# A change to a kernel

A Trainium2 kernel in raw Bass. Each change is traced through the code before it is run; then its result is given, and at the end why.

## The inputs

From the reference program:

~~~python
kernel_name = 'mk_cond_resid_d1_seqx_r2_44c137'
~~~

The reference program's inputs, by name, type and shape:

~~~text
x: float32 [8, 512, 512]
cond_64: float32 [8, 64]
L0_cond_wt: float32 [8, 512]
L0_cond_wg: float32 [8, 64]
L0_cond_w_gate: float32 [8, 512, 256]
L0_cond_w_up: float32 [8, 512, 256]
L0_cond_w_down: float32 [8, 256, 512]
L0_cond_sw_gate: float32 [512, 512]
L0_cond_sw_up: float32 [512, 512]
L0_cond_sw_down: float32 [512, 512]
~~~

## The kernel

This version passes the check below. Parts that the changes do not touch are left out, as marked.

~~~python
import concourse.bass as bass
from concourse import mybir
from contextlib import ExitStack
P = 128
T, H, NE, M, SM, G = 4096, 512, 8, 256, 512, 64
KH = H // P
KM = M // P
KS = SM // P
TOPK = 2
GT = 512
NG = T // GT
TPG = GT // P
NC = T // P
EARLY = 3
U = 4
TILES = -(-(T * TOPK // P + NE - 1) // U) * U
SLOPE = 0.01
SG, SU, SD, FIRST_E = 0, 1, 2, 3
CHUNKS = FIRST_E + 2 * NE
GU_PART = KH * 2 * M
DN_PART = KM * H
E_SIZE = 2 * (GU_PART + DN_PART)
STEP_CHUNKS = [[2], [3], [4], [5], [7], [], [8], [9], [12, 13], [14], [15], [16]]
DOWN_CHUNKS = [[6], [10, 11], [17, 18]]
LOADS = [[5, 6, 7, 8], [9, 10, 11, 12, 13], [14, 15, 16, 17, 18]]
STAGES = 3
HOTS_STEP = 5
C_ID, C_TRI, C_IOTA, C_REV, C_SCAN, C_TOK, C_W = 0, 128, 256, 384, 392, 648, 680
def moe_kernel(nc, x, xT, wtT, wgT, condT, w_gate, w_up, w_down, sw_gate, sw_up, sw_down, consts, out):
    F32, F32R, F16, BF16, I32 = (mybir.dt.float32, mybir.dt.float32r, mybir.dt.float16, mybir.dt.bfloat16,
                                 mybir.dt.int32)
    ALU, ACT, AX = mybir.AluOpType, mybir.ActivationFunctionType, mybir.AxisListType
    xT_v = xT.rearrange("(k p) t -> p k t", p=P)
    wtT_v = wtT.rearrange("(k p) e -> p k e", p=P)
    ctx = ExitStack()
    with ctx:
        def sb(name, shape, dt=F32):
            return ctx.enter_context(nc.sbuf_tensor(name, shape, dt))
        def under(name, shape, dt):
            with nc.sbuf_tensor(name, shape, dt) as t:
                return t
        def sem(name):
            return ctx.enter_context(nc.semaphore(name))
        def sems(name, n):
            return [sem(f"{name}{i}") for i in range(n)]
        WIDE = EARLY
        X_TURN = 1
        assert U == KH
        YW = 2 * TPG
        YB = 4
        slot_rows = nc.dram_tensor("slot_rows", (TILES * P, H), F32, kind="Internal").ap()
# ... lines 52 to 56 left out
        def gu_part(e, part):
            at = e * E_SIZE + part * GU_PART
            return wexp16[:, at:at + GU_PART]
        def dn_part(e, part):
            at = e * E_SIZE + 2 * GU_PART + part * DN_PART
            return wexp16[:, at:at + DN_PART]
# ... lines 63 to 77 left out
        squares = sb("squares", [P, CHUNKS + 1])
        sq_all = sb("sq_all", [P, CHUNKS + 1])
        half_exp = sb("half_exp", [P, CHUNKS + 1], I32)
        scale = sb("scale", [P, CHUNKS + 1])
        inv = sb("inv", [P, CHUNKS + 1])
        x_squares = sb("x_squares", [P, NG])
        inv_sh = sb("inv_sh", [P, 2])
        inv_gu = sb("inv_gu", [P, TILES])
        inv_dn = sb("inv_dn", [P, TILES])
        h_sq = sb("h_sq", [P, U])
        h_exp = sb("h_exp", [P, U], I32)
        h_scale = sb("h_scale", [P, U])
        h_inv = sb("h_inv", [P, U])
        y_scale = sb("y_scale", [P, U])
        X = CHUNKS
        acc = sb("acc", [P, EARLY * TPG, H])
# ... lines 94 to 99 left out
        gs_t = sb("gs_t", [P, 1024])
        gs = gs_t[:, :].rearrange("p (b t) -> p b t", b=2)
        ge = gs_t[:, 0:512].rearrange("p (b t) -> p b t", b=2)
        lt = gs_t[0:NE, :].rearrange("p (b t) -> p b t", b=2)
        ht_early = under("ht_early", [P, 2, KS, GT], F32R)
        htx = sb("htx", [P, 2 * KS * GT])
        xhl_late = htx[:, 0:2048].bitcast(F16).rearrange("p (s k t) -> p s k t", s=2, k=KH)
        xa_late = htx[:, 2048:4096].rearrange("p (k t) -> p k t", k=KH)
        area1 = sb("area1", [P, 2048])
        area2 = sb("area2", [P, 2048])
        xg = area1[:, :].rearrange("p (b h) -> p b h", b=U)
        z = area1[:, :].rearrange("p (b h) -> p b h", b=TPG)
        ysb = area2[:, :].rearrange("p (b h) -> p b h", b=U)
        yg = wexp[:, 4096:4096 + YB * TOPK * H].rearrange("p (b k h) -> p b k h", b=YB, k=TOPK)
        def flat(v):
            return v.rearrange("p c h -> p (c h)")
        def stage(n):
            if n < 2:
                return flat(acc[:, n * TPG:(n + 1) * TPG, :])
            return (area1[:, :], area2[:, :], hot_t[:, 3 * E_SIZE // 2 - 2048:3 * E_SIZE // 2])[(n - 2) % STAGES]
        def x_router(g):
            at = 5 * E_SIZE // 2 + (g - 4) * KH * GT
            return (flat(xa), xb[:, :], htx[:, 0:2048], htx[:, 2048:4096])[g] if g < 4 else wexp[:, at:at + KH * GT]
        def squared(n):
            return [q for q in ((n + 1, n + 2) if n == SD else (n + 2,)) if q < CHUNKS]
        def early(g):
            return isinstance(g, int) and g < EARLY
        scr = wexp[:, 4 * E_SIZE // 2:5 * E_SIZE // 2]
        hot_t = wexp[:, 5 * E_SIZE // 2:]
# ... lines 129 to 133 left out
        def s3(i):
            return scr[:, i * 256:(i + 1) * 256].rearrange("p (c e) -> p c e", e=NE)
        logit, prob, keep, eq = s3(0), s3(1), s3(2), s3(3)
        hot1, hot2, rank, tmp = s3(4), s3(5), s3(6), s3(7)
# ... lines 138 to 143 left out
        member = sb("member", [P, NC, NE], BF16)
        tile_cmp = sb("tile_cmp", [P, TILES, NE])
        bank = [ctx.enter_context(nc.psum_tensor(f"bank{i}", [P, 512], F32)) for i in range(8)]
        ps_g, ps_u, ps_p = bank[0:2], bank[2:4], bank[4:8]
# ... lines 148 to 153 left out
        x_in = sem("x_in")
# ... lines 155 to 158 left out
        exp_in, exp_ok = sem("exp_in"), sem("exp_ok")
        member_ok, rank_mm, tokens_ok, route_ok = sem("member_ok"), sem("rank_mm"), sem("tokens_ok"), sem("route_ok")
        counts_ok, rows_ok, hots_ok, map_mm, map_ok = sem("counts_ok"), sem("rows_ok"), sem("hots_ok"), sem("map_mm"), sem("map_ok")
        xsq_act, xsq_dve, xsum_ok, xall_ok, xscale_ok = sem("xsq_act"), sem("xsq_dve"), sem("xsum_ok"), sem("xall_ok"), sem("xscale_ok")
        sq_ok, all_ok, scale_ok, hi_ok, lo_ok = sem("sq_ok"), sem("all_ok"), sem("scale_ok"), sem("hi_ok"), sem("lo_ok")
        xhi_ok, xlo_ok = sem("xhi_ok"), sem("xlo_ok")
        gu_mm, gs_ok, lg_ok, h_ok, hhi_ok, hlo_ok = (sem("gu_mm"), sem("gs_ok"), sem("lg_ok"), sem("h_ok"),
                                                     sem("hhi_ok"), sem("hlo_ok"))
        p_mm, p_ok = sem("p_mm"), sem("p_ok")
        eidx_ok, xg_in = sem("eidx_ok"), sems("xg_in", U)
        ex_tr, exhi_ok, exlo_ok, eg_mm, eg_ok, elg_ok, eh_ok = (sem("ex_tr"), sem("exhi_ok"), sem("exlo_ok"), sem("eg_mm"),
                                                                sem("eg_ok"), sem("elg_ok"), sem("eh_ok"))
        hsq_ok, hexp_ok, hscale_ok, hinv_ok, yscale_ok, hs_ok = (sem("hsq_ok"), sem("hexp_ok"), sem("hscale_ok"),
# ... lines 172 to 176 left out
        half_ok, comb_ok = sem("half_ok"), sem("comb_ok")
        z_in, z_out, old_out = sems("z_in", TPG), sems("z_out", TPG), sem("old_out")
        block = ctx.enter_context(nc.Block())
        order = list(range(1, NG)) + [0]
        def chunk_loads(n):
            st = stage(n)
            v = st.rearrange("p (k n) -> p k n", k=KH)
            if n < FIRST_E:
                return [(v, (sw_gate, sw_up, sw_down)[n].rearrange("(k p) n -> p k n", p=P))]
            e = (n - FIRST_E) // 2
            if (n - FIRST_E) % 2:
                return [(st[:, 0:DN_PART].rearrange("p (k n) -> p k n", k=KM), w_down[e].rearrange("(k p) n -> p k n", p=P))]
            return [(v[:, :, 0:M], w_gate[e].rearrange("(k p) n -> p k n", p=P)),
                    (v[:, :, M:2 * M], w_up[e].rearrange("(k p) n -> p k n", p=P))]
        def chunk_arrived(n):
            return 16 * sum(len(chunk_loads(i)) for i in range(n % 4, n + 1, 4))
        def chunk_parts(n):
            st = stage(n)
            if n in (SG, SU):
                return st, swgu[:, n, 0].rearrange("p k n -> p (k n)"), swgu[:, n, 1].rearrange("p k n -> p (k n)")
            if n == SD:
                return st, swd[:, 0].rearrange("p k n -> p (k n)"), swd[:, 1].rearrange("p k n -> p (k n)")
            e = (n - FIRST_E) // 2
            if (n - FIRST_E) % 2:
                return st[:, 0:DN_PART], dn_part(e, 0), dn_part(e, 1)
            return st, gu_part(e, 0), gu_part(e, 1)
        @block.sync
        def _(sp):
            def load_chunk(n):
                if n == 1 + STAGES:
                    sp.wait_ge(lt_mm, NG)
                    sp.wait_ge(xsq_act, NG // 2)
                    sp.wait_ge(xsq_dve, NG // 2)
                if n >= 2 + STAGES:
                    sp.wait_ge(hi_ok, n - STAGES + 1)
                    sp.wait_ge(lo_ok, n - STAGES + 1)
                for dst, src in chunk_loads(n):
                    sp.dma_start(dst, src).then_inc(ch_in[n % 4], 16)
            sp.dma_start(wt_sb[:, :, :], wtT_v).then_inc(wt_in, 16)
            for j, g in enumerate(order):
                sp.dma_start(x_router(g).rearrange("p (k t) -> p k t", k=KH), xT_v[:, :, g * GT:(g + 1) * GT]
                             ).then_inc(xt_in[g], 16)
# ... lines 219 to 228 left out
            load_chunk(FIRST_E + 1)
            sp.wait_ge(lo_ok, 2)
            sp.wait_ge(hi_ok, 2)
            for g in range(EARLY):
                if g < EARLY - 1:
                    sp.dma_start(acc[:, g * TPG:(g + 1) * TPG, :],
                                 x[g * GT:(g + 1) * GT, :].rearrange("(c p) h -> p c h", p=P)).then_inc(x_in, 16)
                sp.wait_ge(xhi_ok, g * KH + KH)
                sp.wait_ge(xlo_ok, g * KH + KH)
                if g < EARLY - 1:
                    sp.dma_start(xa, xT_v[:, :, (g + 1) * GT:(g + 2) * GT]).then_inc(xa_in, 16)
# ... lines 240 to 276 left out
        def _(pool):
            def times_token(k):
                pool.wait_ge(hots_ok, k + 1)
                nc.gpsimd.tensor_tensor(hot_v[k], hot_v[k], cst[:, C_TOK:C_TOK + NC].unsqueeze(2)
                                        .to_broadcast([P, NC, TILES]), ALU.mult).then_inc(tokens_ok, 1)
            def all_sum(n):
                pool.wait_ge(sq_ok, n + 1)
                nc.gpsimd.partition_all_reduce(sq_all[:, n:n + 1], squares[:, n:n + 1], P, bass.bass_isa.ReduceOp.add).then_inc(all_ok, 1)
            for n in (SG, SU):
                all_sum(n)
            pool.wait_ge(xsum_ok, 1)
            nc.gpsimd.partition_all_reduce(sq_all[:, X:X + 1], squares[:, X:X + 1], P, bass.bass_isa.ReduceOp.add).then_inc(xall_ok, 1)
            def sums(n):
                for q in squared(n):
                    pool.wait_ge(sq_ok, q)
                    nc.gpsimd.partition_all_reduce(sq_all[:, q:q + 1], squares[:, q:q + 1], P,
                                                   bass.bass_isa.ReduceOp.add).then_inc(all_ok, 1)
            for g in range(EARLY):
                for m in range(KS):
                    s = g * KS + m
                    pool.wait_ge(hhi_ok, s + 1)
                    nc.gpsimd.tensor_tensor(ht_early[:, 1, m, :], gs[:, m % 2, :], ht_early[:, 0, m, :], ALU.subtract
                                            ).then_inc(hlo_ok, 1)
                    for n in STEP_CHUNKS[s]:
                        sums(n)
                    if s == HOTS_STEP:
                        times_token(0)
                    if s == HOTS_STEP + 1:
                        times_token(1)
                for n in DOWN_CHUNKS[g]:
                    sums(n)
            def index_x(i, b):
                nc.gpsimd.tensor_copy(idx_e[:, b:b + 1], slot_tok[:, bass.ds(i, 1)]).then_inc(eidx_ok, 1)
            def gather_x(b):
                nc.gpsimd.indirect_dma_start(out=xg[:, b, :], out_offset=None, in_=x,
                                             in_offset=bass.IndirectOffsetOnAxis(ap=idx_e[:, b:b + 1], axis=0)
                                             ).then_inc(xg_in[b], 16)
            def turn_x(j, b):
                i = j * U + b
                pool.wait_ge(ex_tr, i - (U - 2))
                pool.wait_ge(eidx_ok, i + 1)
                index_x(i + 1, (b + 1) % U)
                gather_x(b)
            pool.wait_ge(map_ok, 1)
            index_x(0, 0)
            pool.wait_ge(hi_ok, CHUNKS - 1)
            pool.wait_ge(lo_ok, CHUNKS - 1)
            for b in range(U - 1):
                pool.wait_ge(eidx_ok, b + 1)
                index_x(b + 1, b + 1)
                gather_x(b)
            turn_x(0, U - 1)
            with pool.Fori(1, TILES // U - 1) as j:
                for b in range(U):
                    turn_x(j, b)
            for b in range(U - 1):
                turn_x(TILES // U - 1, b)
            pool.wait_ge(ex_tr, TILES - U)
            pool.wait_ge(eidx_ok, TILES)
            gather_x(U - 1)
            def index_y(c, b):
                nc.gpsimd.tensor_copy(idx_c[:, b, :], pos[:, :, bass.ds(c, 1)].rearrange("p k o -> p (k o)")).then_inc(cidx_ok, 1)
            def gather_y(n, b):
                for k in range(TOPK):
                    nc.gpsimd.indirect_dma_start(out=yg[:, b, k, :], out_offset=None, in_=slot_rows,
                                                 in_offset=bass.IndirectOffsetOnAxis(ap=idx_c[:, n:n + 1, k:k + 1]
                                                                                     .rearrange("p n k -> p (n k)"), axis=0)
                                                 ).then_inc(yg_in[b], 16)
            def turn_y(q, n, c_next):
                if not isinstance(q, int) or q >= YB:
                    pool.wait_ge(comb_ok, q - (YB - 1))
                pool.wait_ge(cidx_ok, q + 1)
                index_y(c_next, (n + 1) % YW)
                gather_y(n, n % YB)
            def wide_order(g, old):
                return [c for t in range(TPG) for c in (g * TPG + t, old + t)] + [g * TPG + TPG]
# ... lines 353 to 363 left out
            for q in range(q0, NC - 1):
                turn_y(q, q % YW, (EARLY + WIDE) * TPG + q - q0 + 1)
            pool.wait_ge(comb_ok, NC - YB)
            pool.wait_ge(cidx_ok, NC)
            gather_y((NC - 1) % YW, (NC - 1) % YB)
        @block.scalar
        def _(act):
            A, C = nc.scalar.activation, ACT.Copy
            def square(n):
                act.wait_ge(ch_in[n % 4], chunk_arrived(n))
                v, high, _ = chunk_parts(n)
                A(high.bitcast(BF16), v, ACT.Square, accum_out=squares[:, n:n + 1]).then_inc(sq_ok, 1)
            def high(n):
                v, hi, _ = chunk_parts(n)
                if n == SD:
                    act.wait_ge(ch_in[n % 4], chunk_arrived(n))
                    A(hi, v, C).then_inc(hi_ok, 1)
                else:
                    act.wait_ge(scale_ok, n + 1 - (n > SD))
                    A(hi, v, C, scale=scale[:, n:n + 1]).then_inc(hi_ok, 1)
            def squares_behind(n):
                for q in squared(n):
                    if q == FIRST_E + 8:
                        act.wait_ge(route_ok, 1)
                    if q == FIRST_E + 10:
                        act.wait_ge(map_mm, 1)
                    if q == CHUNKS - 1:
                        act.wait_ge(lo_ok, CHUNKS - 2)
                    square(q)
            for j in range(1, NG, 2):
                act.wait_ge(xt_in[order[j]], 16)
                if j > 1:
                    act.wait_ge(xsq_act, j // 2)
                A(dump[0], x_router(order[j]), ACT.Square, accum_out=x_squares[:, j:j + 1]).then_inc(xsq_act, 1)
                if j == 1:
                    act.wait_ge(cst_in, 48)
                    A(tri[:, :], cst[:, C_TRI:C_TRI + P], C)
                    A(ones[:, :], cst[:, C_TRI:C_TRI + P], C, bias=1.0, scale=0.0).then_inc(cast, 1)
                    square(SG)
                if j == 3:
# ... lines 404 to 407 left out
            def x_high(g):
                src, dst = (xa, xhl_early) if early(g) else (xa_late, xhl_late)
                if isinstance(g, int) and g == 0:
                    act.wait_ge(xscale_ok, 1)
                    act.wait_ge(lt_mm, order.index(1) + 1)
                else:
                    act.wait_ge(xa_in, g * 16)
                    act.wait_ge(gu_mm, g * KS)
                for k in range(KH):
                    A(dst[:, 0, k, :], src[:, k, :], C, scale=scale[:, X:X + 1]).then_inc(xhi_ok, 1)
            def shared_gate(s, b, first=False):
                act.wait_ge(gu_mm, s + 1)
                if not first:
                    act.wait_ge(hlo_ok, s - 1)
                A(gs[:, b, :], ps_g[b][:, :], C, scale=inv_sh[:, 0:1]).then_inc(gs_ok, 1)
            def h_high(s, m, ht):
                act.wait_ge(h_ok, s + 1)
                A(ht[:, 0, m, :], gs[:, m % 2, :], C).then_inc(hhi_ok, 1)
            x_high(0)
            act.wait_ge(exp_in, 1)
            A(prob, keep, ACT.Exp).then_inc(exp_ok, 1)
            for g in range(EARLY):
                for m in range(KS):
# ... lines 431 to 442 left out
            def x_high_e(i, b):
                act.wait_ge(ex_tr, i + 1)
                A(xts[:, b, 0, :], ps_x[b][:, :], C, scale=scale[:, X:X + 1]).then_inc(exhi_ok, 1)
            def gate_out(i, b, first=False):
                act.wait_ge(eg_mm, i + 1)
                if not first:
                    act.wait_ge(hsq_ok, i - 1)
                A(ge[:, b, :], ps_gu[b][:, 0:M], C, scale=inv_gu[:, bass.ds(i, 1)]).then_inc(eg_ok, 1)
            def h_square(i, b, b4):
                act.wait_ge(eh_ok, i + 1)
                A(ge[:, b, :], he[:, b, :], ACT.Square, accum_out=h_sq[:, b4:b4 + 1]).then_inc(hsq_ok, 1)
            def h_high_e(i, b):
                act.wait_ge(eh_tr, i + 1)
                A(hts[:, b, 0, :], ps_h[b][:, 0:M], C).then_inc(ehhi_ok, 1)
            def y_rows(i, b, b4, stored):
                act.wait_ge(ey_mm, i + 1)
                if stored is not None:
                    act.wait_ge(y_out[b4], stored)
                A(ysb[:, b4, :], ps_y[b][:, :], C, scale=y_scale[:, b4:b4 + 1]).then_inc(ey_ok, 1)
# ... lines 462 to 501 left out
        def _(dve):
            step = [0]
            def then(ins):
                step[0] += 1
                ins.then_inc(r_step, 1)
                dve.wait_ge(r_step, step[0])
            def bc(v):
                return v.unsqueeze(2).to_broadcast([P, NC, NE])
            V = nc.vector
            TWO23 = float(1 << 23)
            def power(sq, ex, sc, iv):
                then(V.tensor_scalar(ex, sq.bitcast(I32), 24, None, ALU.logical_shift_right))
                V.tensor_scalar(sc.bitcast(I32), ex, -TWO23, 204 * TWO23, ALU.mult, ALU.add)
                return V.tensor_scalar(iv.bitcast(I32), ex, TWO23, 50 * TWO23, ALU.mult, ALU.add)
            def chunk_scale(n):
                dve.wait_ge(all_ok, n + 1 - (n > SD))
                c = slice(n, n + 1)
                power(sq_all[:, c], half_exp[:, c], scale[:, c], inv[:, c]).then_inc(scale_ok, 1)
            def chunk_low(n):
                v, hi, lo = chunk_parts(n)
                dve.wait_ge(hi_ok, n + 1)
                if n == SD:
                    V.tensor_tensor(lo, v, hi, ALU.subtract).then_inc(lo_ok, 1)
                else:
                    V.scalar_tensor_tensor(lo, v, scale[:, n:n + 1], hi, ALU.mult, ALU.subtract).then_inc(lo_ok, 1)
            def x_scale():
                dve.wait_ge(xsq_act, NG // 2)
                dve.wait_ge(xsq_dve, NG // 2)
                V.tensor_reduce(squares[:, X:X + 1], x_squares[:, :], AX.X, ALU.add).then_inc(xsum_ok, 1)
                dve.wait_ge(xall_ok, 1)
                then(power(sq_all[:, X:X + 1], half_exp[:, X:X + 1], scale[:, X:X + 1], inv[:, X:X + 1]))
                V.tensor_scalar(inv_sh[:, :], inv[:, SG:SU + 1], inv[:, X:X + 1], None, ALU.mult).then_inc(xscale_ok, 1)
            for j, g in enumerate(order):
                if j % 2 == 0:
                    dve.wait_ge(xt_in[g], 16)
                    if j:
                        dve.wait_ge(xsq_dve, j // 2)
                    V.scalar_tensor_tensor(dump[1], x_router(g), 1.0, x_router(g), ALU.mult, ALU.mult,
# ... lines 540 to 549 left out
                V.tensor_scalar(lt[:, j % 2, :], ps_lt[j % 2][0:NE, :], bias_sb[:, g:g + 1], 0.5,
                                ALU.add, ALU.mult).then_inc(lt_ok, 1)
                if j == 1:
                    chunk_scale(SG)
# ... lines 554 to 556 left out
                if j == 5:
                    chunk_low(SU)
            def x_low(g):
                src, dst = (xa, xhl_early) if early(g) else (xa_late, xhl_late)
                for k in range(KH):
                    dve.wait_ge(xhi_ok, g * KH + (k + 1))
                    V.scalar_tensor_tensor(dst[:, 1, k, :], src[:, k, :], scale[:, X:X + 1], dst[:, 0, k, :],
                                           ALU.mult, ALU.subtract).then_inc(xlo_ok, 1)
            mx, den, m1, m2, r1, r2, wsum = (small[:, i] for i in range(7))
            dve.wait_ge(log_tr, NG)
            then(V.tensor_copy(logit, ps_log[:, 0:NC * NE].rearrange("p (c e) -> p c e", e=NE)))
            then(V.tensor_reduce(mx, logit, AX.X, ALU.max))
            V.tensor_tensor(keep, logit, bc(mx), ALU.subtract).then_inc(exp_in, 1)
            x_low(0)
            dve.wait_ge(exp_ok, 1)
            then(V.tensor_reduce(den, prob, AX.X, ALU.add))
            then(V.reciprocal(den, den))
            then(V.tensor_tensor(prob, prob, bc(den), ALU.mult))
            rev = cst[:, C_REV:C_REV + NE].unsqueeze(1).to_broadcast([P, NC, NE])
            then(V.tensor_reduce(m1, prob, AX.X, ALU.max))
            then(V.tensor_tensor(eq, prob, bc(m1), ALU.is_equal))
            then(V.tensor_tensor(eq, eq, rev, ALU.mult))
            then(V.tensor_reduce(r1, eq, AX.X, ALU.max))
            then(V.tensor_tensor(hot1, rev, bc(r1), ALU.is_equal))
            then(V.scalar_tensor_tensor(keep, hot1, -2.0, prob, ALU.mult, ALU.add))
            then(V.tensor_reduce(m2, keep, AX.X, ALU.max))
            then(V.tensor_tensor(eq, keep, bc(m2), ALU.is_equal))
            then(V.tensor_tensor(eq, eq, rev, ALU.mult))
            then(V.tensor_reduce(r2, eq, AX.X, ALU.max))
            then(V.tensor_tensor(hot2, rev, bc(r2), ALU.is_equal))
            V.tensor_tensor(member[:, :, :], hot1, hot2, ALU.add).then_inc(member_ok, 1)
            end = etmp[:, 2]
            def weights():
                then(V.tensor_tensor(wsum, m1, m2, ALU.add))
                then(V.tensor_scalar(wsum, wsum, 1e-20, None, ALU.add))
                then(V.reciprocal(wsum, wsum))
                V.tensor_tensor(wts[:, 0, :], m1, wsum, ALU.mult)
                V.tensor_tensor(wts[:, 1, :], m2, wsum, ALU.mult)
            def positions():
                dve.wait_ge(rank_mm, 1)
                V.tensor_copy(rank, ps_rank[:, 0:NC * NE].rearrange("p (c e) -> p c e", e=NE))
                V.tensor_copy(cnt_ec, ps_cnt[:, 0:NC * NE].rearrange("p (c e) -> p e c", e=NE)).then_inc(counts_ok, 1)
                dve.wait_ge(counts_ok, 1)
                cnt_f = cnt_ec.rearrange("p e c -> p (e c)")
                cum_f = cum_ec.rearrange("p e c -> p (e c)")
                then(V.tensor_tensor_scan(cum_f, cst[:, C_SCAN:C_SCAN + NE * NC], cnt_f, 0.0, ALU.mult, ALU.add))
                then(V.tensor_tensor(cnt_ec, cum_ec, cnt_ec, ALU.subtract))
                then(V.tensor_tensor(rank, rank, cnt_ec.rearrange("p e c -> p c e"), ALU.add))
            def tiles_of_experts():
                tot, tiles, _, base, one = (etmp[:, i] for i in range(5))
                then(V.tensor_scalar(tot, cum_ec[:, :, NC - 1], float(P - 1), None, ALU.add))
                then(V.tensor_copy(eint, tot))
                then(V.tensor_scalar(eint, eint, 7, None, ALU.logical_shift_right))
                then(V.tensor_copy(tiles, eint))
                then(V.memset(one, 1.0))
                then(V.tensor_tensor_scan(end, one, tiles, 0.0, ALU.mult, ALU.add))
                then(V.tensor_tensor(base, end, tiles, ALU.subtract))
                then(V.tensor_scalar(base, base, float(P), None, ALU.mult))
                then(V.tensor_tensor(rank, rank, base.unsqueeze(1).to_broadcast([P, NC, NE]), ALU.add))
            def slots():
                for k, hot in enumerate((hot1, hot2)):
                    then(V.tensor_tensor(tmp, hot, rank, ALU.mult))
                    then(V.tensor_reduce(small[:, 8 + k], tmp, AX.X, ALU.add))
                then(V.tensor_copy(pos[:, :, :], small[:, 8:10, :]))
                V.tensor_scalar(row_i[:, 0:TOPK, :], pos[:, :, :], P - 1, None, ALU.bitwise_and)
                then(V.tensor_scalar(row_i[:, TOPK:2 * TOPK, :], pos[:, :, :], 7, None, ALU.logical_shift_right))
                then(V.tensor_copy(row_f[:, :, :], row_i[:, :, :]))
                tb = [P, TILES, NE]
                then(V.tensor_tensor(tile_cmp[:, :, :], end.unsqueeze(1).to_broadcast(tb),
                                     cst[:, C_IOTA:C_IOTA + TILES].unsqueeze(2).to_broadcast(tb), ALU.is_le))
                then(V.tensor_reduce(tile_f[:, :], tile_cmp[:, :, :], AX.X, ALU.add))
                then(V.tensor_scalar(tile_f[:, :], tile_f[:, :], float(NE - 1), None, ALU.min))
                V.tensor_copy(tile_exp[:, :], tile_f[0:1, :]).then_inc(route_ok, 1)
            def tile_hots():
                tb = [P, TILES, NE]
                then(V.tensor_tensor(tile_cmp[:, :, :], cst[:, C_IOTA:C_IOTA + NE].unsqueeze(1).to_broadcast(tb),
                                     tile_f[:, :].unsqueeze(2).to_broadcast(tb), ALU.is_equal))
            def tile_scales():
                tb = [P, TILES, NE]
                prod = gs_t[:, 0:TILES * NE].rearrange("p (t e) -> p t e", e=NE)
                dve.wait_ge(hlo_ok, EARLY * KS)
                igu = inv[:, FIRST_E:CHUNKS:2]
                idn = inv[:, FIRST_E + 1:CHUNKS:2]
                for src, dst in ((igu, inv_gu), (idn, inv_dn)):
                    then(V.tensor_tensor(prod, tile_cmp[:, :, :], src.unsqueeze(1).to_broadcast(tb), ALU.mult))
                    then(V.tensor_reduce(dst[:, :], prod, AX.X, ALU.add))
                V.tensor_scalar(inv_gu[:, :], inv_gu[:, :], inv[:, X:X + 1], None, ALU.mult).then_inc(tiles_ok, 1)
                dve.wait_ge(tiles_ok, 1)
            def hot_tiles(k):
                V.tensor_tensor(hot_v[k], cst[:, C_IOTA:C_IOTA + TILES].unsqueeze(1).to_broadcast([P, NC, TILES]),
                                row_f[:, TOPK + k].unsqueeze(2).to_broadcast([P, NC, TILES]), ALU.is_equal
                                ).then_inc(hots_ok, 1)
            def hot_rows(k):
                V.tensor_tensor(hot_row[:, k], cst[:, C_IOTA:C_IOTA + P].unsqueeze(1).to_broadcast([P, NC, P]),
                                row_f[:, k].unsqueeze(2).to_broadcast([P, NC, P]), ALU.is_equal).then_inc(rows_ok, 1)
            def shared_h(s, m, ht, chunks=()):
                b = m % 2
                g = gs[:, b, :]
                dve.wait_ge(gs_ok, s + 1)
                V.scalar_tensor_tensor(g, g, SLOPE, g, ALU.mult, ALU.max).then_inc(lg_ok, 1)
                dve.wait_ge(lg_ok, s + 1)
                V.scalar_tensor_tensor(g, ps_u[b][:, :], inv_sh[:, 1:2], g, ALU.mult, ALU.mult).then_inc(h_ok, 1)
                for n in chunks:
                    chunk_low(n)
                if ht is ht_late:
                    dve.wait_ge(hhi_ok, s + 1)
                    V.tensor_tensor(ht[:, 1, m, :], g, ht[:, 0, m, :], ALU.subtract).then_inc(hlo_ok, 1)
            def add_p(rows, g, t):
                dve.wait_ge(p_mm, g * TPG + (t + 1))
                V.tensor_tensor(rows, ps_p[t][:, :], rows, ALU.add).then_inc(p_ok, 1)
            def scales(chunks):
                for n in chunks:
                    if n != SD:
                        chunk_scale(n)
            routing = {1: [weights], 2: [positions], HOTS_STEP: [lambda: hot_tiles(0), lambda: hot_tiles(1)],
                       6: [lambda: hot_rows(0)], 7: [lambda: hot_rows(1)], 2 * KS: [tile_hots]}
            for g in range(EARLY):
                for m in range(KS):
                    s = g * KS + m
                    if s == 2 * KS:
                        dve.wait_ge(map_mm, 1)
                        V.tensor_scalar(slot_tok[:, :], ps_map[:, 0:TILES], float(T // 2), None, ALU.add).then_inc(map_ok, 1)
                    scales(STEP_CHUNKS[s])
                    shared_h(s, m, ht_early, STEP_CHUNKS[s])
                    for part in routing.get(s, ()):
                        part()
                if g + 1 < EARLY:
                    x_low(g + 1)
                if g == 0:
                    tiles_of_experts()
                    slots()
                dve.wait_ge(x_in, 16 * (g + 1))
                chunks = DOWN_CHUNKS[g]
                scales(chunks[:1])
                for i, n in enumerate(chunks):
                    scales(chunks[i + 1:i + 2])
                    if n == CHUNKS - 1:
                        tile_scales()
                    chunk_low(n)
                if g < EARLY - 1:
                    for t in range(TPG):
                        add_p(acc[:, g * TPG + t, :], g, t)
            def expert_h(i, b, b4, first, last=False):
                g, h = ge[:, b, :], he[:, b, :]
                dve.wait_ge(eg_ok, i + 1)
                V.scalar_tensor_tensor(g, g, SLOPE, g, ALU.mult, ALU.max).then_inc(elg_ok, 1)
                dve.wait_ge(elg_ok, i + 1)
                if not first:
                    dve.wait_ge(eh_tr, i - 1)
                V.scalar_tensor_tensor(h, ps_gu[b][:, M:2 * M], inv_gu[:, bass.ds(i, 1)], g, ALU.mult, ALU.mult
                                       ).then_inc(eh_ok, 1)
                if not last:
                    x_low_e(i + 2, b)
                c = slice(b4, b4 + 1)
                dve.wait_ge(hsq_ok, i + 1)
                V.tensor_scalar(h_exp[:, c], h_sq[:, c].bitcast(I32), 24, None, ALU.logical_shift_right).then_inc(hexp_ok, 1)
                dve.wait_ge(hexp_ok, i + 1)
                V.tensor_scalar(h_scale[:, c].bitcast(I32), h_exp[:, c], -TWO23, 204 * TWO23, ALU.mult, ALU.add
                                ).then_inc(hscale_ok, 1)
                V.tensor_scalar(h_inv[:, c].bitcast(I32), h_exp[:, c], TWO23, 50 * TWO23, ALU.mult, ALU.add
                                ).then_inc(hinv_ok, 1)
                dve.wait_ge(hscale_ok, i + 1)
                V.tensor_scalar(h, h, h_scale[:, c], None, ALU.mult).then_inc(hs_ok, 1)
                dve.wait_ge(hinv_ok, i + 1)
                V.tensor_tensor(y_scale[:, c], h_inv[:, c], inv_dn[:, bass.ds(i, 1)], ALU.mult).then_inc(yscale_ok, 1)
            def x_low_e(i, b):
                dve.wait_ge(exhi_ok, i + 1)
                V.scalar_tensor_tensor(xts[:, b, 1, :], ps_x[b][:, :], scale[:, X:X + 1], xts[:, b, 0, :],
                                       ALU.mult, ALU.subtract).then_inc(exlo_ok, 1)
            def h_low_e(i, b):
                dve.wait_ge(ehhi_ok, i + 1)
                V.tensor_tensor(hts[:, b, 1, :], ps_h[b][:, 0:M], hts[:, b, 0, :], ALU.subtract).then_inc(ehlo_ok, 1)
            x_low_e(0, 0)
            x_low_e(1, 1)
            for t in range(TPG):
                add_p(acc[:, (EARLY - 1) * TPG + t, :], EARLY - 1, t)
            for i in range(U * (X_TURN + 1)):
                b = i % U
                if i >= U:
                    dve.wait_ge(ey_ok, i - 3)
                expert_h(i, b % 2, b, i < 2)
                if i >= 1:
                    h_low_e(i - 1, (b - 1) % 2)
                if i >= U * X_TURN:
                    dve.wait_ge(xhi_ok, EARLY * KH + b + 1)
                    V.scalar_tensor_tensor(xhl_late[:, 1, b, :], xa_late[:, b, :], scale[:, X:X + 1], xhl_late[:, 0, b, :],
                                           ALU.mult, ALU.subtract).then_inc(xlo_ok, 1)
            with dve.Fori(X_TURN + 1, TILES // U - 1) as j:
                for b in range(U):
# ... lines 746 to 754 left out
            def combine(rows, c, q, b, turns):
                dve.wait_ge(yg_in[b], turns * 32)
                V.scalar_tensor_tensor(rows, yg[:, b, 0, :], wts[:, 0, bass.ds(c, 1)], rows, ALU.mult, ALU.add
                                       ).then_inc(half_ok, 1)
                dve.wait_ge(half_ok, q + 1)
                return V.scalar_tensor_tensor(rows, yg[:, b, 1, :], wts[:, 1, bass.ds(c, 1)], rows, ALU.mult, ALU.add
                                              ).then_inc(comb_ok, 1)
# ... lines 762 to 788 left out
        def _(pe):
            mm = nc.tensor.matmul
            ident = cst[:, C_ID:C_ID + P]
            PASSES = ((0, 0), (0, 1), (1, 0))
            pe.wait_ge(wt_in, 16)
            def logits_tr(j):
                pe.wait_ge(lt_ok, j + 1)
                for t in range(TPG):
                    c = order[j] * TPG + t
                    last = nc.tensor.transpose(ps_log[:, c * NE:(c + 1) * NE], lt[:, j % 2, t * P:(t + 1) * P],
                                               ident[0:NE, 0:NE])
                last.then_inc(log_tr, 1)
# ... lines 801 to 814 left out
            def gate_up(s, m, g, first=False):
                b = m % 2
                xhl = xhl_early if early(g) else xhl_late
                if not first:
                    pe.wait_ge(h_ok, s - 1)
                for which, ps in ((0, ps_g), (1, ps_u)):
                    n = 0
                    for k in range(KH):
                        if m == 0 and which == 0:
                            pe.wait_ge(xlo_ok, g * KH + (k + 1))
                        for wp, xp in PASSES:
                            last = mm(ps[b][:, :], swgu[:, which, wp, k, m * P:(m + 1) * P], xhl[:, xp, k, :],
                                      start=n == 0, stop=n == 3 * KH - 1)
                            n += 1
                last.then_inc(gu_mm, 1)
# ... lines 830 to 840 left out
            def downs(g, between=None):
                pe.wait_ge(hlo_ok, g * KS + KS - 1)
                down(g, range(KS - 1))
                if between is not None:
                    between()
                pe.wait_ge(hlo_ok, g * KS + KS)
                down(g, [KS - 1])
            def slot_map():
                pe.wait_ge(rows_ok, TOPK)
                pe.wait_ge(tokens_ok, TOPK)
                pe.wait_ge(h_ok, 2 * KS)
                n = 0
                for k in range(TOPK):
                    for c in range(NC):
                        last = mm(ps_map[:, 0:TILES], hot_row[:, k, c, :], hot_v[k][:, c, :],
                                  start=n == 0, stop=n == TOPK * NC - 1)
                        n += 1
                last.then_inc(map_mm, 1)
            pe.wait_ge(lo_ok, 2)
            for g in range(EARLY):
                for m in range(KS):
                    s = g * KS + m
                    if s == 2 * KS + 1:
                        pe.wait_ge(map_ok, 1)
                    gate_up(s, m, g, first=s < 2)
                    if s == 1:
                        pe.wait_ge(cast, 1)
                        pe.wait_ge(member_ok, 1)
                        mem = member[:, :, :].rearrange("p c e -> p (c e)")
                        mm(ps_rank[:, 0:NC * NE], tri[:, :], mem, start=True, stop=True)
                        mm(ps_cnt[:, 0:NC * NE], ones[:, :], mem, start=True, stop=True).then_inc(rank_mm, 1)
                if g == 0:
                    pe.wait_ge(counts_ok, 1)
                    pe.wait_ge(lo_ok, SD + 1)
                downs(g, between=slot_map if g == 1 else None)
            def x_tr(i, b, b4, turn):
                pe.wait_ge(xg_in[b4], turn)
                for k in range(KH):
                    last = nc.tensor.transpose(ps_x[b][:, k * P:(k + 1) * P], xg[:, b4, k * P:(k + 1) * P], ident)
                last.then_inc(ex_tr, 1)
# ... lines 881 to 892 left out
            def h_tr(i, b):
                pe.wait_ge(hs_ok, i + 1)
                for m in range(KM):
                    last = nc.tensor.transpose(ps_h[b][:, m * P:(m + 1) * P], he[:, b, m * P:(m + 1) * P], ident)
                last.then_inc(eh_tr, 1)
# ... lines 898 to 910 left out
            def expert(i):
                return nc.tensor.value_load(tile_exp[0:1, bass.ds(i, 1)], min_val=0, max_val=NE - 1)
# ... lines 913 to 948 left out
def kernel(**inputs):
# ... lines 950 to 952 left out
    def lay(a):
        return np.ascontiguousarray(a)
# ... lines 955 to 973 left out
    args = [nc.dram_tensor(n, a.shape, mybir.dt.from_np(a.dtype), kind="ExternalInput").ap() for n, a in arrays.items()]
    args.append(nc.dram_tensor("out_dram", (T, H), mybir.dt.float32, kind="ExternalOutput").ap())
# ... lines 976 to 979 left out
~~~

## The check

Each version is built for the chip and then run in the instruction-level simulator with its race detector on. The run must end, and the outputs must be finite and agree with the reference within bounds. A version can fail by a data race, a semaphore race, a deadlock, NaN or inf, wrong values, a read of memory that it has not written, or a refusal by the build. The simulator fills memory that was never written with NaN and refuses most reads of bytes that still belong to an earlier tile.

## Change 1, to the kernel above

~~~diff
--- before.py
+++ after.py
@@ -20,11 +20,12 @@
 GU_PART = KH * 2 * M
 DN_PART = KM * H
 E_SIZE = 2 * (GU_PART + DN_PART)
-STEP_CHUNKS = [[2], [3], [4], [5], [7], [], [8], [9], [12, 13], [14], [15], [16]]
-DOWN_CHUNKS = [[6], [10, 11], [17, 18]]
+STEP_CHUNKS = [[], [2], [3], [4], [5], [], [], [6], [10], [11, 12], [13, 14], [15, 16]]
+DOWN_CHUNKS = [[], [7, 8, 9], [17, 18]]
 LOADS = [[5, 6, 7, 8], [9, 10, 11, 12, 13], [14, 15, 16, 17, 18]]
-STAGES = 3
-HOTS_STEP = 5
+ROOM_OF = {5: 2, 6: 3, 7: 4, 8: 5, 9: 6, 10: 7, 11: 8, 12: 9, 13: 10, 15: 11, 16: 13, 17: 12, 18: 15}
+HOTS_STEP = 4
+POOL_LEAKY = 2 * KS
 C_ID, C_TRI, C_IOTA, C_REV, C_SCAN, C_TOK, C_W = 0, 128, 256, 384, 392, 648, 680
 def moe_kernel(nc, x, xT, wtT, wgT, condT, w_gate, w_up, w_down, sw_gate, sw_up, sw_down, consts, out):
     F32, F32R, F16, BF16, I32 = (mybir.dt.float32, mybir.dt.float32r, mybir.dt.float16, mybir.dt.bfloat16,
@@ -81,7 +82,7 @@
         scale = sb("scale", [P, CHUNKS + 1])
         inv = sb("inv", [P, CHUNKS + 1])
         x_squares = sb("x_squares", [P, NG])
-        inv_sh = sb("inv_sh", [P, 2])
+        inv_sh = sb("inv_sh", [P, 3])
         inv_gu = sb("inv_gu", [P, TILES])
         inv_dn = sb("inv_dn", [P, TILES])
         h_sq = sb("h_sq", [P, U])
@@ -103,6 +104,7 @@
         lt = gs_t[0:NE, :].rearrange("p (b t) -> p b t", b=2)
         ht_early = under("ht_early", [P, 2, KS, GT], F32R)
         htx = sb("htx", [P, 2 * KS * GT])
+        sloped = htx[:, KS * GT:].rearrange("p (m t) -> p m t", m=KS)
         xhl_late = htx[:, 0:2048].bitcast(F16).rearrange("p (s k t) -> p s k t", s=2, k=KH)
         xa_late = htx[:, 2048:4096].rearrange("p (k t) -> p k t", k=KH)
         area1 = sb("area1", [P, 2048])
@@ -116,7 +118,15 @@
         def stage(n):
             if n < 2:
                 return flat(acc[:, n * TPG:(n + 1) * TPG, :])
-            return (area1[:, :], area2[:, :], hot_t[:, 3 * E_SIZE // 2 - 2048:3 * E_SIZE // 2])[(n - 2) % STAGES]
+            if n == 14:
+                return hot_t[:, 2 * E_SIZE // 2 - DN_PART:2 * E_SIZE // 2]
+            if n == 16:
+                return hot_t[:, 3 * E_SIZE // 2 - DN_PART:3 * E_SIZE // 2]
+            if n == 17:
+                return area2[:, :]
+            if n == 18:
+                return area1[:, 1024:2048]
+            return (area1[:, :], area2[:, :], hot_t[:, 3 * E_SIZE // 2 - 2048:3 * E_SIZE // 2])[(n - 2) % 3]
         def x_router(g):
             at = 5 * E_SIZE // 2 + (g - 4) * KH * GT
             return (flat(xa), xb[:, :], htx[:, 0:2048], htx[:, 2048:4096])[g] if g < 4 else wexp[:, at:at + KH * GT]
@@ -162,7 +172,7 @@
         xsq_act, xsq_dve, xsum_ok, xall_ok, xscale_ok = sem("xsq_act"), sem("xsq_dve"), sem("xsum_ok"), sem("xall_ok"), sem("xscale_ok")
         sq_ok, all_ok, scale_ok, hi_ok, lo_ok = sem("sq_ok"), sem("all_ok"), sem("scale_ok"), sem("hi_ok"), sem("lo_ok")
         xhi_ok, xlo_ok = sem("xhi_ok"), sem("xlo_ok")
-        gu_mm, gs_ok, lg_ok, h_ok, hhi_ok, hlo_ok = (sem("gu_mm"), sem("gs_ok"), sem("lg_ok"), sem("h_ok"),
+        gu_mm, gs_ok, slope_ok, lg_ok, h_ok, hhi_ok, hlo_ok = (sem("gu_mm"), sem("gs_ok"), sem("slope_ok"), sem("lg_ok"), sem("h_ok"),
                                                      sem("hhi_ok"), sem("hlo_ok"))
         p_mm, p_ok = sem("p_mm"), sem("p_ok")
         eidx_ok, xg_in = sem("eidx_ok"), sems("xg_in", U)
@@ -180,12 +190,13 @@
         order = list(range(1, NG)) + [0]
         def chunk_loads(n):
             st = stage(n)
-            v = st.rearrange("p (k n) -> p k n", k=KH)
             if n < FIRST_E:
+                v = st.rearrange("p (k n) -> p k n", k=KH)
                 return [(v, (sw_gate, sw_up, sw_down)[n].rearrange("(k p) n -> p k n", p=P))]
             e = (n - FIRST_E) // 2
             if (n - FIRST_E) % 2:
                 return [(st[:, 0:DN_PART].rearrange("p (k n) -> p k n", k=KM), w_down[e].rearrange("(k p) n -> p k n", p=P))]
+            v = st.rearrange("p (k n) -> p k n", k=KH)
             return [(v[:, :, 0:M], w_gate[e].rearrange("(k p) n -> p k n", p=P)),
                     (v[:, :, M:2 * M], w_up[e].rearrange("(k p) n -> p k n", p=P))]
         def chunk_arrived(n):
@@ -203,13 +214,15 @@
         @block.sync
         def _(sp):
             def load_chunk(n):
-                if n == 1 + STAGES:
+                if n == 4:
                     sp.wait_ge(lt_mm, NG)
                     sp.wait_ge(xsq_act, NG // 2)
                     sp.wait_ge(xsq_dve, NG // 2)
-                if n >= 2 + STAGES:
-                    sp.wait_ge(hi_ok, n - STAGES + 1)
-                    sp.wait_ge(lo_ok, n - STAGES + 1)
+                if n == 14:
+                    sp.wait_ge(map_mm, 1)
+                if n in ROOM_OF:
+                    sp.wait_ge(hi_ok, ROOM_OF[n] + 1)
+                    sp.wait_ge(lo_ok, ROOM_OF[n] + 1)
                 for dst, src in chunk_loads(n):
                     sp.dma_start(dst, src).then_inc(ch_in[n % 4], 16)
             sp.dma_start(wt_sb[:, :, :], wtT_v).then_inc(wt_in, 16)
@@ -294,15 +307,16 @@
             for g in range(EARLY):
                 for m in range(KS):
                     s = g * KS + m
+                    if s < POOL_LEAKY:
+                        pool.wait_ge(slope_ok, s + 1)
+                        nc.gpsimd.tensor_tensor(gs[:, m % 2, :], gs[:, m % 2, :], sloped[:, m, :], ALU.subtract).then_inc(lg_ok, 1)
+                    if HOTS_STEP <= s < HOTS_STEP + TOPK:
+                        times_token(s - HOTS_STEP)
                     pool.wait_ge(hhi_ok, s + 1)
                     nc.gpsimd.tensor_tensor(ht_early[:, 1, m, :], gs[:, m % 2, :], ht_early[:, 0, m, :], ALU.subtract
                                             ).then_inc(hlo_ok, 1)
                     for n in STEP_CHUNKS[s]:
                         sums(n)
-                    if s == HOTS_STEP:
-                        times_token(0)
-                    if s == HOTS_STEP + 1:
-                        times_token(1)
                 for n in DOWN_CHUNKS[g]:
                     sums(n)
             def index_x(i, b):
@@ -319,9 +333,12 @@
                 gather_x(b)
             pool.wait_ge(map_ok, 1)
             index_x(0, 0)
-            pool.wait_ge(hi_ok, CHUNKS - 1)
-            pool.wait_ge(lo_ok, CHUNKS - 1)
+            pool.wait_ge(hi_ok, ROOM_OF[18] + 1)
+            pool.wait_ge(lo_ok, ROOM_OF[18] + 1)
             for b in range(U - 1):
+                if b == 2:
+                    pool.wait_ge(hi_ok, CHUNKS)
+                    pool.wait_ge(lo_ok, CHUNKS)
                 pool.wait_ge(eidx_ok, b + 1)
                 index_x(b + 1, b + 1)
                 gather_x(b)
@@ -387,8 +404,8 @@
                         act.wait_ge(route_ok, 1)
                     if q == FIRST_E + 10:
                         act.wait_ge(map_mm, 1)
-                    if q == CHUNKS - 1:
-                        act.wait_ge(lo_ok, CHUNKS - 2)
+                    if q in (16, 18):
+                        act.wait_ge(lo_ok, q - 1)
                     square(q)
             for j in range(1, NG, 2):
                 act.wait_ge(xt_in[order[j]], 16)
@@ -419,7 +436,10 @@
                 act.wait_ge(gu_mm, s + 1)
                 if not first:
                     act.wait_ge(hlo_ok, s - 1)
-                A(gs[:, b, :], ps_g[b][:, :], C, scale=inv_sh[:, 0:1]).then_inc(gs_ok, 1)
+                pool_leaky = isinstance(s, int) and s < POOL_LEAKY
+                A(gs[:, b, :], ps_g[b][:, :], ACT.Relu if pool_leaky else C, scale=inv_sh[:, 0:1]).then_inc(gs_ok, 1)
+                if pool_leaky:
+                    A(sloped[:, s % KS, :], ps_g[b][:, :], ACT.Relu, scale=inv_sh[:, 2:3]).then_inc(slope_ok, 1)
             def h_high(s, m, ht):
                 act.wait_ge(h_ok, s + 1)
                 A(ht[:, 0, m, :], gs[:, m % 2, :], C).then_inc(hhi_ok, 1)
@@ -530,7 +550,8 @@
                 V.tensor_reduce(squares[:, X:X + 1], x_squares[:, :], AX.X, ALU.add).then_inc(xsum_ok, 1)
                 dve.wait_ge(xall_ok, 1)
                 then(power(sq_all[:, X:X + 1], half_exp[:, X:X + 1], scale[:, X:X + 1], inv[:, X:X + 1]))
-                V.tensor_scalar(inv_sh[:, :], inv[:, SG:SU + 1], inv[:, X:X + 1], None, ALU.mult).then_inc(xscale_ok, 1)
+                then(V.tensor_scalar(inv_sh[:, 0:2], inv[:, SG:SU + 1], inv[:, X:X + 1], None, ALU.mult))
+                V.tensor_scalar(inv_sh[:, 2:3], inv_sh[:, 0:1], -SLOPE, None, ALU.mult).then_inc(xscale_ok, 1)
             for j, g in enumerate(order):
                 if j % 2 == 0:
                     dve.wait_ge(xt_in[g], 16)
@@ -563,11 +584,11 @@
                     V.scalar_tensor_tensor(dst[:, 1, k, :], src[:, k, :], scale[:, X:X + 1], dst[:, 0, k, :],
                                            ALU.mult, ALU.subtract).then_inc(xlo_ok, 1)
             mx, den, m1, m2, r1, r2, wsum = (small[:, i] for i in range(7))
+            x_low(0)
             dve.wait_ge(log_tr, NG)
             then(V.tensor_copy(logit, ps_log[:, 0:NC * NE].rearrange("p (c e) -> p c e", e=NE)))
             then(V.tensor_reduce(mx, logit, AX.X, ALU.max))
             V.tensor_tensor(keep, logit, bc(mx), ALU.subtract).then_inc(exp_in, 1)
-            x_low(0)
             dve.wait_ge(exp_ok, 1)
             then(V.tensor_reduce(den, prob, AX.X, ALU.add))
             then(V.reciprocal(den, den))
@@ -578,13 +599,14 @@
             then(V.tensor_tensor(eq, eq, rev, ALU.mult))
             then(V.tensor_reduce(r1, eq, AX.X, ALU.max))
             then(V.tensor_tensor(hot1, rev, bc(r1), ALU.is_equal))
-            then(V.scalar_tensor_tensor(keep, hot1, -2.0, prob, ALU.mult, ALU.add))
-            then(V.tensor_reduce(m2, keep, AX.X, ALU.max))
-            then(V.tensor_tensor(eq, keep, bc(m2), ALU.is_equal))
-            then(V.tensor_tensor(eq, eq, rev, ALU.mult))
-            then(V.tensor_reduce(r2, eq, AX.X, ALU.max))
-            then(V.tensor_tensor(hot2, rev, bc(r2), ALU.is_equal))
-            V.tensor_tensor(member[:, :, :], hot1, hot2, ALU.add).then_inc(member_ok, 1)
+            def second_choice():
+                then(V.scalar_tensor_tensor(keep, hot1, -2.0, prob, ALU.mult, ALU.add))
+                then(V.tensor_reduce(m2, keep, AX.X, ALU.max))
+                then(V.tensor_tensor(eq, keep, bc(m2), ALU.is_equal))
+                then(V.tensor_tensor(eq, eq, rev, ALU.mult))
+                then(V.tensor_reduce(r2, eq, AX.X, ALU.max))
+                then(V.tensor_tensor(hot2, rev, bc(r2), ALU.is_equal))
+                V.tensor_tensor(member[:, :, :], hot1, hot2, ALU.add).then_inc(member_ok, 1)
             end = etmp[:, 2]
             def weights():
                 then(V.tensor_tensor(wsum, m1, m2, ALU.add))
@@ -592,11 +614,12 @@
                 then(V.reciprocal(wsum, wsum))
                 V.tensor_tensor(wts[:, 0, :], m1, wsum, ALU.mult)
                 V.tensor_tensor(wts[:, 1, :], m2, wsum, ALU.mult)
-            def positions():
+            def counts():
                 dve.wait_ge(rank_mm, 1)
                 V.tensor_copy(rank, ps_rank[:, 0:NC * NE].rearrange("p (c e) -> p c e", e=NE))
                 V.tensor_copy(cnt_ec, ps_cnt[:, 0:NC * NE].rearrange("p (c e) -> p e c", e=NE)).then_inc(counts_ok, 1)
                 dve.wait_ge(counts_ok, 1)
+            def positions():
                 cnt_f = cnt_ec.rearrange("p e c -> p (e c)")
                 cum_f = cum_ec.rearrange("p e c -> p (e c)")
                 then(V.tensor_tensor_scan(cum_f, cst[:, C_SCAN:C_SCAN + NE * NC], cnt_f, 0.0, ALU.mult, ALU.add))
@@ -652,8 +675,9 @@
             def shared_h(s, m, ht, chunks=()):
                 b = m % 2
                 g = gs[:, b, :]
-                dve.wait_ge(gs_ok, s + 1)
-                V.scalar_tensor_tensor(g, g, SLOPE, g, ALU.mult, ALU.max).then_inc(lg_ok, 1)
+                if not (isinstance(s, int) and s < POOL_LEAKY):
+                    dve.wait_ge(gs_ok, s + 1)
+                    V.scalar_tensor_tensor(g, g, SLOPE, g, ALU.mult, ALU.max).then_inc(lg_ok, 1)
                 dve.wait_ge(lg_ok, s + 1)
                 V.scalar_tensor_tensor(g, ps_u[b][:, :], inv_sh[:, 1:2], g, ALU.mult, ALU.mult).then_inc(h_ok, 1)
                 for n in chunks:
@@ -668,8 +692,12 @@
                 for n in chunks:
                     if n != SD:
                         chunk_scale(n)
-            routing = {1: [weights], 2: [positions], HOTS_STEP: [lambda: hot_tiles(0), lambda: hot_tiles(1)],
-                       6: [lambda: hot_rows(0)], 7: [lambda: hot_rows(1)], 2 * KS: [tile_hots]}
+            def adds(g):
+                dve.wait_ge(x_in, 16 * (g + 1))
+                for t in range(TPG):
+                    add_p(acc[:, g * TPG + t, :], g, t)
+            behind = {0: [second_choice], 1: [weights], 2: [counts], 5: [lambda: hot_rows(0)], 6: [lambda: hot_rows(1)],
+                      7: [lambda: adds(0)], 2 * KS: [lambda: adds(1), tile_hots]}
             for g in range(EARLY):
                 for m in range(KS):
                     s = g * KS + m
@@ -678,14 +706,16 @@
                         V.tensor_scalar(slot_tok[:, :], ps_map[:, 0:TILES], float(T // 2), None, ALU.add).then_inc(map_ok, 1)
                     scales(STEP_CHUNKS[s])
                     shared_h(s, m, ht_early, STEP_CHUNKS[s])
-                    for part in routing.get(s, ()):
+                    for part in behind.get(s, ()):
                         part()
                 if g + 1 < EARLY:
                     x_low(g + 1)
                 if g == 0:
+                    positions()
                     tiles_of_experts()
                     slots()
-                dve.wait_ge(x_in, 16 * (g + 1))
+                    hot_tiles(0)
+                    hot_tiles(1)
                 chunks = DOWN_CHUNKS[g]
                 scales(chunks[:1])
                 for i, n in enumerate(chunks):
@@ -693,9 +723,6 @@
                     if n == CHUNKS - 1:
                         tile_scales()
                     chunk_low(n)
-                if g < EARLY - 1:
-                    for t in range(TPG):
-                        add_p(acc[:, g * TPG + t, :], g, t)
             def expert_h(i, b, b4, first, last=False):
                 g, h = ge[:, b, :], he[:, b, :]
                 dve.wait_ge(eg_ok, i + 1)
@@ -728,8 +755,7 @@
                 V.tensor_tensor(hts[:, b, 1, :], ps_h[b][:, 0:M], hts[:, b, 0, :], ALU.subtract).then_inc(ehlo_ok, 1)
             x_low_e(0, 0)
             x_low_e(1, 1)
-            for t in range(TPG):
-                add_p(acc[:, (EARLY - 1) * TPG + t, :], EARLY - 1, t)
+            adds(EARLY - 1)
             for i in range(U * (X_TURN + 1)):
                 b = i % U
                 if i >= U:
@@ -863,7 +889,7 @@
                     if s == 2 * KS + 1:
                         pe.wait_ge(map_ok, 1)
                     gate_up(s, m, g, first=s < 2)
-                    if s == 1:
+                    if s == 2:
                         pe.wait_ge(cast, 1)
                         pe.wait_ge(member_ok, 1)
                         mem = member[:, :, :].rearrange("p c e -> p (c e)")
~~~

### Trace

1. Hunks, in order.
   - Constants: new `STEP_CHUNKS` and `DOWN_CHUNKS`; `STAGES` becomes `ROOM_OF`; `HOTS_STEP` 4; `POOL_LEAKY` = 8.
   - `inv_sh` widens to 3 columns. `sloped` is a view of `htx` columns 2048 to 4096.
   - `stage(n)`: special places for 14, 16, 17, 18; the others keep `[(n - 2) % 3]`.
   - Semaphore `slope_ok`; `chunk_loads` builds `v` later.
   - `load_chunk`: waits come from `ROOM_OF`, plus `map_mm` for 14.
   - Pool: leaky subtract, `times_token` earlier, new gather waits on `area1`.
   - Scalar: a `lo_ok` wait for squares 16 and 18; two Relu outputs.
   - Vector: `inv_sh[:, 2:3]`; `x_low(0)`, `second_choice`, `counts`, `positions`, `hot_tiles` and `adds` move.
   - PE: rank matmuls move to `s == 2`.

2. Leaky arithmetic and operands. With v the scaled gate, ScalarE writes `Relu(v)` into `gs` and `Relu(-0.01 v)` into `sloped`, and Pool subtracts. Positive v gives v; v = -1 gives 0 - 0.01 = -0.01. Pool reads only SBUF, `gs` and `sloped`; the Trainium skill says GpSimd cannot touch PSUM, and ScalarE does the PSUM reads here. `inv_sh[:, 2:3]` is written before `xscale_ok`, and `then(...)` orders it behind columns 0 and 1. Values and operands hold.

3. Does `sloped` collide with anything? `x_router(3)` is `htx[:, 2048:4096]`. Its matmuls precede `gate_up` on PE, and `gu_mm` is waited on before `sloped` is written. Its squares precede `xscale_ok`. For reuse, slot m is written at s = m and at s = m + 4. Pool reads it at s before `hlo_ok` s + 1; at s + 4 ScalarE waits `hlo_ok` >= s + 3. Closed for the early groups. The later load of `xa_late` lies in lines left out.

4. Does `lg_ok` mix incrementers? Pool gives counts 1 to 8 for s = 0..7 and DVE gives 9 at s = 8. DVE has itself waited for 8 at s = 7, so no other increment can stand in.

5. Does the moved routing stall? PE at s = 2 waits `member_ok`, made by `second_choice` after `shared_h(0)`, while `gate_up(2)` needs only `h_ok` 1. `counts` follows `shared_h(2)`, and PE issues the rank matmuls right behind `gate_up(2)`. `downs(0)` waits `lo_ok` 3; chunk 2 is at step 1. `adds(0)` at s = 7 needs `downs(0)`, which PE issues before `gate_up(4)`. `hot_tiles` follows `slots`, and Pool consumes at s = 4 and 5. `slot_map` needs `rows_ok` 2 (s = 5, 6) and `h_ok` 8, and DVE waits `map_mm` only at s = 8. No cycle appears.

6. Do chunk steps stall? At s = 9 chunks are [11, 12]; square 13 waits `map_mm`, already met. At s = 10, [13, 14]: square 16 waits `lo_ok` 15, chunk 14's low, done at that step. At s = 11, `chunk_scale(16)` needs square 16, issued at s = 10. Square 18 waits `lo_ok` 17, chunk 16's low. The ring flows.

7. Which stage has each chunk? Sizes: `E_SIZE // 2` = 3072, so the tail of `hot_t` is columns 7168 to 9216.
   - `area1`: (n - 2) % 3 == 0 gives 2, 5, 8, 11; 18 takes columns 1024 to 2048.
   - `area2`: 3, 6, 9, 12 and 15, since (15 - 2) % 3 = 13 % 3 = 1; and 17 by its own line.
   - `hot_t` tail: 4, 7, 10, 13. Chunk 16 takes 8192 to 9216, chunk 14 takes 5120 to 6144.

8. Are those places freed by the waits of `ROOM_OF`? Chunk 5 waits for 2, 6 for 3, through 13 for 10: each names the former holder. Chunk 16 waits for 13, the holder of the tail. Chunk 14 waits for `map_mm`, the last reader of `hot_v` there. These close.

9. Chunk 15: `ROOM_OF[15]` is 11, so the sync queue waits `hi_ok` >= 12 and `lo_ok` >= 12. That proves chunk 11 done, but chunk 11 lies in `area1`. The place of 15 is `area2`, held by chunk 12, whose last reads are `high(12)` and `chunk_low(12)`. Their completion is `hi_ok` 13 and `lo_ok` 13. Both chunks are processed at s = 9, so as `chunk_low(11)` raises `lo_ok` to 12, the DMA may start while DVE still has `V.scalar_tensor_tensor(lo, v, scale[:, n:n + 1], hi, ...)` of chunk 12 ahead. Does another wait cover it? `map_mm` for 14 comes from group 1, before s = 8, so it does not.

10. Chunk 17: `stage(17)` is `area2`, and `ROOM_OF[17]` is 12, so the waits are 13 on both counters. The preceding 16 already waited for 14, so these are met at once. Chunk 15 sits in `area2` then; its processing (`hi_ok` 16, `lo_ok` 16) is at s = 11. The wait for 14 shows chunk 13 done, not 15. So the DMA of 17 is issued behind that of 15 without any wait on 15's arrival or its readers. The Trainium skill's DMA page says two DMAs on one engine are not ordered and that only the completion semaphore orders them. Here even the writes of 15 and 17 to one memory are unordered, and `square(15)`, `high(15)` and `chunk_low(15)` read beside the write.

11. Could the left-out sync lines close this? Lines 219 to 228 and 240 to 276 hold the calls. `LOADS` lists [14, 15, 16, 17, 18] as one group; a wait on chunk 15 between 16 and 17 is not shown, and is not guessed at. The shape of `ROOM_OF` (15 behind 11, 18 behind 15) and the gathers into `area1` behind `ROOM_OF[18] + 1` = 16 all treat 15 as an `area1` chunk, while `stage` puts it in `area2`. So the table and the map disagree.

12. Remaining place: chunk 18 in `area1[1024:2048]` waits for 16, past 11's end, so it is safe. Gathers for b = 0, 1 use `area1` columns 0 to 1024, free after 11; b = 2 waits all `CHUNKS`. Load counters `ch_in[n % 4]` pair 11 with 15 and 13 with 17, each behind the former's processing, so no count mixes.

13. Weighing: routing, leaky and semaphore counts hold. The first fault is the DMA of chunk 15 over chunk 12, unordered with `chunk_low(12)`; the second, plainer on any schedule, is 17 over 15 in `area2`. Wrong weights could follow, but the race detector should meet the unordered access first. The forecast is a data race.

Verdict before the run: it fails with a data race (chance of passing: 4 in 100).

### Result

The version failed with a data race.

~~~text
RaceCondition: Single-core race (core 0)
WRITE(area2) without proper synchronization with prior op READ(area2) which is DVE instruction #155, but this WRITE is only synchronized with DVE instructions through #154. The current op is SDMA packets on HWDGE queue of SP (qSPDynamicHW) engines 0,1,2,3,4,5,6,7,8,9,10,11,12,13,14,15 (#38 on engine 0).
Prior Instruction I-1674 : DVE TensorScalarPtr wait:S[hi_ok]>=13 out=[dt.float16@wexp_set+29696:[[49152, 128], [1, 1024]]] in=[dt.float32@area2_set:[[2048, 128], [1, 1024]], dt.float32@scale_set+12:[[20, 128], [1, 1]], dt.float16@wexp_set+28672:[[49152, 128], [1, 1024]]] op0=AluOpType.mult reverse0=False op1=AluOpType.subtract reverse1=False apply_transpose=False is_tensor_scalar_addr=False is_scalar_tensor_tensor=True is_tensor_tensor_scan=False negate_second_output=False  update:S[lo_ok]++1
Current Instruction I-122 :  SP DMACopy wait:S[lo_ok]>=12 out=[dt.float32@area2_set:[[2048, 128], [512, 4], [1, 256]]] in=[dt.float32@in_w_gate_set+786432:[[256, 128], [32768, 4], [1, 256]]] queue=qSPDynamicHW mode=Copy oob_is_err=True cce_op=AluOpType.bypass single_packet=False ant_dge_precooked=True  update:S[ch_in3]+=16
~~~

## Trying a fix

Steps 9 and 11 found it: the DMA's w_gate offset 786432 is chunk 15, waiting for `lo_ok` 12, while DVE #155 reads chunk 12. Placing 15 in `area1` matches `ROOM_OF` and the gathers, and also clears chunk 17's overlap from step 10.

~~~diff
--- before.py
+++ after.py
@@ -121,4 +121,6 @@
             if n == 14:
                 return hot_t[:, 2 * E_SIZE // 2 - DN_PART:2 * E_SIZE // 2]
+            if n == 15:
+                return area1[:, :]
             if n == 16:
                 return hot_t[:, 3 * E_SIZE // 2 - DN_PART:3 * E_SIZE // 2]
~~~

Chunk 15 now takes all 2048 columns of `area1` after chunk 11. Chunk 17 follows 12 in `area2`; chunk 18 and the first gathers wait for 15. The load semaphores keep their pairs, and no wait is added. The new risk is small, but `sloped` shares `htx` with later loads in left-out lines, and moved routing may hide a second race. A pass is likely. Chance of passing: 84 in 100.

The patched version passed the check.

The run confirms that with chunk 15 in `area1` the simulator finds no race and the values hold; the patched version was not run on a chip. The patch cures the fault, adds no wait and keeps the change whole. Mending `ROOM_OF` instead would need 12 for chunk 15 and 15 for chunk 17. The forecast's later loads over `sloped` were a guess at left-out lines.

## Why change 1 failed

The deciding rule is that a write must be ordered after every earlier access to the bytes that it overwrites, reads and writes alike; the race detector's message applies it to one read. Before the change one modulus gave both place and wait: chunk n waited for chunk n - 3, so chunk 15 waited for 12, in the same area.

The version was not run on a chip, where its result could be wrong: the Trainium skill's architecture page calls unsynchronised access to the same memory a real hazard, so chunk 12's low part could be computed from chunk 15's weights.

The trace in hindsight. The forecast of a data race was right, and step 9 decided it. Step 3 is incomplete: `under` frees `ht_early` before `htx` of the same size is allocated, so `sloped[:, m, :]` probably shares its bytes with `ht_early[:, 1, m, :]`, which `downs(0)` reads. Its conclusion stands, since PE issues `downs(0)` before `gate_up(4)` and ScalarE waits for `gu_mm` 5 before it writes slot 0 again.

The second fault, step 10's chunk 17 over chunk 15 in `area2`, follows from the printed waits as likely but is not named by the message; the patched version lacks it, since 15 is then in `area1`. Step 3 (router matmuls of `x_router(3)`, and the later `xa_late` load), step 6 (where `squares_behind` is called) and step 8 (the place of `hot_v`) rest partly on left-out lines. Step 11's doubt about the left-out sync lines is settled for chunk 15: none of them protected it. The patched version's pass settles the remaining doubts for the simulator only.

To carry over. When a modular staging ring becomes a table of waits plus special places, work out for each chunk its buffer and the previous holder of those bytes, and check that the table names that holder or a later chunk, or that another wait covers it. A later chunk serves here because `hi_ok` and `lo_ok` count the chunks in order.
